# A change to a kernel

A Trainium2 kernel in Tile for eight cores. Each change is traced through the code before it is run; then its result is given, and at the end why.

## The inputs

From the reference program:

~~~python
kernel_name = 'mk_seq_postln_d1_jaxref_r8_20e676'
_drawn_inputs = setup_float32
def setup_float32(seed: int=0):
    np.random.seed(seed)
    _w = jnp.asarray
    def _L0_attn_setup():
        import jax, jax.numpy as jnp
        import numpy as np
        N_HEAD = 32
        ROPE_BASE = 10000.0
        def _rope_cos_sin(T, n_elem, dtype):
            theta = 1.0 / ROPE_BASE ** (jnp.arange(0, n_elem, 2, dtype=dtype) / n_elem)
            seq_idx = jnp.arange(T, dtype=dtype)
            idx_theta = jnp.outer(seq_idx, theta)
            idx_theta2 = jnp.concatenate([idx_theta, idx_theta], axis=-1)
            return (jnp.cos(idx_theta2), jnp.sin(idx_theta2))
        def _apply_rope(x, cos, sin):
            d2 = x.shape[-1] // 2
            rot = jnp.concatenate([-x[..., d2:], x[..., :d2]], axis=-1)
            return x * cos + rot * sin
        key = jax.random.key(0)
        k1, k2, k3, k4 = jax.random.split(key, 4)
        B, T, C = (1, 256, 512)
        s_in = 1.0 / np.sqrt(C)
        return {'x': jax.random.normal(k1, (B, T, C), jnp.float32), 'w_attn': jax.random.normal(k2, (3 * C, C), jnp.float32) * s_in, 'w_proj': jax.random.normal(k3, (C, C), jnp.float32) * s_in, 'adapter_wte': jax.random.normal(k4, (10, C), jnp.float32), 'gating': jnp.ones((1,), jnp.float32)}
    _L0_attn_in = _L0_attn_setup()
    def _L0_ffn_setup():
        import jax, jax.numpy as jnp
        import numpy as np
        TOP_K = 2
        SCALING = 32.0 / 64.0
        key = jax.random.key(0)
        ks = jax.random.split(key, 6)
        Bsz, S, Din, Dout, R, E = (4, 256, 512, 512, 64, 16)
        x = jax.random.normal(ks[0], (Bsz, S, Din), dtype=jnp.float32)
        base_w = jax.random.normal(ks[1], (Dout, Din), dtype=jnp.float32) * 0.02
        base_b = jax.random.normal(ks[2], (Dout,), dtype=jnp.float32) * 0.02
        A = jax.random.normal(ks[3], (R, Din), dtype=jnp.float32) * (1.0 / np.sqrt(Din))
        B = jax.random.normal(ks[4], (E, Dout, R), dtype=jnp.float32) * 0.02
        router_w = jax.random.normal(ks[5], (E, Din), dtype=jnp.float32) * 0.02
        return {'x': x, 'base_w': base_w, 'base_b': base_b, 'A': A, 'B': B, 'router_w': router_w}
    _L0_ffn_in = _L0_ffn_setup()
    _d = {'L0_attn_x': _L0_attn_in['x'], 'L0_attn_w_attn': _L0_attn_in['w_attn'], 'L0_attn_w_proj': _L0_attn_in['w_proj'], 'L0_attn_adapter_wte': _L0_attn_in['adapter_wte'], 'L0_attn_gating': _L0_attn_in['gating'], 'L0_ffn_base_w': _L0_ffn_in['base_w'], 'L0_ffn_base_b': _L0_ffn_in['base_b'], 'L0_ffn_A': _L0_ffn_in['A'], 'L0_ffn_B': _L0_ffn_in['B'], 'L0_ffn_router_w': _L0_ffn_in['router_w']}
    _x0 = _d['L0_attn_x']
    _d['L0_attn_x'] = jax.random.normal(jax.random.fold_in(jax.random.key(0), 1), (2, 1024, 512), dtype=_x0.dtype)
    del _x0
    return _d
def setup_float32(seed=0):
    import zlib
    import numpy as np
    out = dict(_drawn_inputs(seed))
    spreads = {}
    factors = {'L0_ffn_base_b': 3.179}
    for name, (base, spread) in spreads.items():
        noise = np.random.default_rng([zlib.crc32(name.encode()), seed]).standard_normal(out[name].shape)
        drawn = base * np.exp(spread * noise) if base else spread * noise
        out[name] = jnp.asarray(drawn.astype(out[name].dtype))
    for name, factor in factors.items():
        out[name] = (out[name] * factor).astype(out[name].dtype)
    return out
def setup_inputs():
    return {k: jnp.asarray(v).astype(jnp.bfloat16) for k, v in setup_float32(0).items()}
~~~

## The kernel

This version passes the check below.

~~~python
import numpy as np
import ml_dtypes
import concourse.bass as bass
from concourse import mybir
from concourse.libnrt import (
    PhysicalAddress,
    get_dma_mask_from_physical,
    logical_to_physical_core_id,
)
BF = mybir.dt.bfloat16
F32 = mybir.dt.float32
I32 = mybir.dt.int32
U32 = mybir.dt.uint32
AF = mybir.ActivationFunctionType
ALU = mybir.AluOpType
AX = mybir.AxisListType
ET = mybir.EngineType
GROUPS = [list(range(8))]
BLOCKS = [(0, 512), (512, 512)]
CHUNKS = [(0, 512, 0), (512, 512, 1)]
LIMIT = 280.0 * 280.0
NEG = -1.0e30
WARM = 8
KEEP = 2
def input_shard_spec():
    return {"L0_attn_x": ("core_a", None, None)}
def _np_bf(a):
    return np.ascontiguousarray(a).astype(ml_dtypes.bfloat16)
def _constants():
    eye = np.eye(128, dtype=np.float32)
    rot = np.zeros((128, 256), np.float32)
    for h in range(8):
        for d in range(16):
            rot[16 * h + d, 32 * h + d] = 1.0
            if d < 8:
                rot[16 * h + d + 8, 32 * h + 16 + d] = -1.0
            else:
                rot[16 * h + d - 8, 32 * h + 16 + d] = 1.0
    dupsum = np.zeros((128, 128), np.float32)
    sumonly = np.zeros((128, 128), np.float32)
    duptop = np.zeros((128, 128), np.float32)
    for j in range(4):
        for d in range(16):
            for s in (0, 16):
                for t in (0, 16):
                    dupsum[32 * j + d + s, 32 * j + d + t] = 1.0
                sumonly[32 * j + d + s, 32 * j + d] = 1.0
                duptop[32 * j + d, 32 * j + d + s] = 1.0
    ones32 = np.zeros((128, 32), np.float32)
    for j in range(4):
        ones32[32 * j : 32 * j + 32, 8 * j : 8 * j + 8] = 1.0
    kk, qq = np.meshgrid(np.arange(128), np.arange(128), indexing="ij")
    mneg = np.where(kk > qq, NEG, 0.0)
    early = np.concatenate([eye, rot, dupsum, ones32, 0.5 * ones32], axis=1)
    selv = np.zeros((2, 128, 128), np.float32)
    for g in range(2):
        for j in range(4):
            for d in range(16):
                selv[g, 32 * j + d, 16 * (4 * g + j) + d] = 1.0
    lsel = np.zeros((2, 128, 8), np.float32)
    for g in range(2):
        for j in range(4):
            lsel[g, 32 * j + 16, 4 * g + j] = 1.0
    amask = np.zeros((128, 4), np.float32)
    for j in range(4):
        amask[32 * j : 32 * j + 32, j] = 1.0
    vmask = np.zeros((128, 128), np.float32)
    for h in range(8):
        vmask[10 * h : 10 * h + 10, 16 * h : 16 * h + 16] = 1.0
    late = np.concatenate(
        [selv[0], selv[1], lsel[0], lsel[1], amask, vmask, duptop, sumonly, mneg], axis=1
    )
    theta = 1.0 / 10000.0 ** (np.arange(0, 16, 2) / 16.0)
    ang = np.outer(np.arange(1024), theta)
    ang = np.concatenate([ang, ang], axis=1)
    tab = np.concatenate([np.cos(ang).T, np.sin(ang).T], axis=0)
    tab = np.concatenate([tab] * 4, axis=0)
    f = np.zeros((128, 21), np.float32)
    f[:, 0] = 1e-5
    f[:, 1] = ((np.arange(128) % 32) < 16).astype(np.float32)
    f[:, 2] = ((np.arange(128) % 32) == 16).astype(np.float32)
    f[:, 3] = ((np.arange(128) % 32) == 17).astype(np.float32)
    f[:, 4:20] = np.arange(16)[None, :]
    f[:, 20] = f[:, 3] * NEG
    return _np_bf(early), _np_bf(late), _np_bf(tab), f
def kernel(tc, ins, outs):
    nc = tc.nc
    with tc.sbuf_pool(name="sb", bufs=1) as pool, tc.sbuf_pool(name="rot", bufs=2) as rot, tc.psum_pool(
        name="ps", bufs=1
    ) as pp:
        with tc.manual_schedule(engines={ET.PE, ET.Activation, ET.DVE, ET.Pool, ET.SP}):
            _body(tc, nc, ins, outs, pool, rot, pp)
class Lane:
    def __init__(self, *gens):
        self.q = list(gens)
        self.kind = None
    def add(self, *gens):
        self.q.extend(gens)
    def _next(self):
        while self.q:
            try:
                self.kind = next(self.q[0])
                return
            except StopIteration:
                self.q.pop(0)
                self.kind = None
    def early(self):
        if self.kind == "A":
            self._next()
    def step(self):
        if self.kind != "A":
            self._next()
    def drain(self):
        while self.q:
            self._next()
def _body(tc, nc, ins, outs, pool, rot, pp):
    PE, ACT, DVE, PO, SP = nc.tensor, nc.scalar, nc.vector, nc.gpsimd, nc.sync
    c_early, c_late, c_tab, c_f = _constants()
    NE, NL = c_early.shape[1], c_late.shape[1]
    d_early = nc.inline_tensor(c_early, name="c_early")
    d_late = nc.inline_tensor(c_late, name="c_late")
    d_tab = nc.inline_tensor(c_tab, name="c_tab")
    d_f = nc.inline_tensor(c_f, name="c_f")
    d_mbig = nc.inline_tensor(
        _np_bf(np.where(np.arange(896)[None, :] - 384 > np.arange(128)[:, None], NEG, 0.0)), name="c_mbig"
    )
    x = ins["L0_attn_x"]
    w = ins["L0_attn_w_attn"]
    NC = len(CHUNKS)
    cst = pool.tile([128, NE], BF, name="cst")
    cl = pool.tile([128, NL], BF, name="cl")
    tab = pool.tile([128, 1024], BF, name="tab")
    mbig = pool.tile([128, 896], BF, name="mbig")
    cf = pool.tile([128, 21], F32, name="cf")
    xt = pool.tile([128, 8, 512], BF, name="xt")
    wn = pool.tile([128, 3, 512], BF, name="wn")
    wte = pool.tile([10, 512], BF, name="wte")
    gat = pool.tile([128, 1], BF, name="gat")
    xres = pool.tile([128, NC, 512], BF, name="xres")
    w2n = pool.tile([128, 4, 128], BF, name="w2n")
    bn = pool.tile([128, 4, 2, 64], BF, name="bn")
    arn = pool.tile([128, 512], BF, name="arn")
    rtn = pool.tile([16, 512], BF, name="rtn")
    biasb = pool.tile([128, 512], BF, name="biasb")
    SP.dma_start(out=cst[:], in_=d_early[:, :])
    for i in range(2):
        (ACT if i == 0 else SP).dma_start(out=xt[:, 2 * i : 2 * i + 2, :],
                                          in_=x[0, 256 * i : 256 * i + 256, :].rearrange("(t p) c -> p t c", p=128))
    pid_s = nc.partition_id(engines=[ET.SP, ET.Activation, ET.DVE])
    hg = pid_s % 4
    ACT.dma_start(
        out=wn[:],
        in_=w.rearrange("(s o) c -> o s c", s=3)[bass.ds(hg * 128, 128), :, :],
    )
    ACT.dma_start(out=tab[:], in_=d_tab[:, :])
    ACT.dma_start(out=cf[:], in_=d_f[:, :])
    SP.dma_start(out=wte[:], in_=ins["L0_attn_adapter_wte"][:, :])
    SP.dma_start(out=cl[:], in_=d_late[:, :])
    SP.dma_start(out=xt[:, 4:8, :], in_=x[0, 512:1024, :].rearrange("(t p) c -> p t c", p=128))
    SP.dma_start(out=gat[:], in_=ins["L0_attn_gating"][:].partition_broadcast(128))
    col = bass.ds(hg * 128, 128)
    with tc.If(pid_s < 4) as cmp:
        SP.dma_start(out=w2n[:], in_=ins["L0_attn_w_proj"].rearrange("(t p) c -> p t c", p=128)[:, :, col])
    with cmp.Else():
        SP.dma_start(out=w2n[:], in_=ins["L0_ffn_base_w"].rearrange("(t p) c -> p t c", p=128)[:, :, col])
    for e in range(2):
        SP.dma_start(
            out=bn[:, :, e, :],
            in_=ins["L0_ffn_B"][bass.ds(pid_s * 2 + e, 1), :, :].rearrange("e (t p) r -> p (e t) r", p=128),
        )
    SP.dma_start(out=arn[0:64, :], in_=ins["L0_ffn_A"][:, :])
    SP.dma_start(out=arn[64:128, :], in_=ins["L0_ffn_A"][:, :])
    SP.dma_start(out=rtn[:], in_=ins["L0_ffn_router_w"][:, :])
    for ci, (c0, cn, _) in enumerate(CHUNKS):
        T = cn // 4
        SP.dma_start(out=xres[:T, ci, :], in_=x[0, bass.ds(hg * T + c0, T), :])
    ident = cst[:, 0:128]
    o = 128
    rotm = cst[:, o : o + 256]; o += 256
    dupsum = cst[:, o : o + 128]; o += 128
    ones_q = cst[:, o : o + 32]; o += 32
    ones_k = cst[:, o : o + 32]; o += 32
    selv = [cl[:, 0:128], cl[:, 128:256]]
    lsel = [cl[:, 256:264], cl[:, 264:272]]
    o = 272
    amask = cl[:, o : o + 4]; o += 4
    vmask = cl[:, o : o + 128]; o += 128
    duptop = cl[:, o : o + 128]; o += 128
    sumonly = cl[:, o : o + 128]; o += 128
    mneg = cl[:, o : o + 128]; o += 128
    eps = cf[:, 0:1]
    mcol = cf[:, 1:2]
    ocol = cf[:, 2:3]
    hcol = cf[:, 3:4]
    hbig = cf[:, 20:21]
    iota16 = cf[:, 4:20]
    warm = pool.tile([128, 1], F32, name="warm")
    wz = pool.tile([128, 512], BF, name="wz")
    DVE.memset(warm[:], 1.0)
    DVE.memset(wz[:], 0.0)
    ACT.preload_act_table_set("natural_log_exp_and_others")
    xT = pool.tile([128, 4, 1024], BF, name="xT")
    wqT = pool.tile([128, 4, 256], BF, name="wqT")
    wkT = pool.tile([128, 4, 256], BF, name="wkT")
    wvT = pool.tile([128, 4, 128], BF, name="wvT")
    qa = [pool.tile([128, 1024], BF, name=f"qa{g}") for g in range(2)]
    ka = [pool.tile([128, 1024], BF, name=f"ka{g}") for g in range(2)]
    kd = [pool.tile([128, 1024], BF, name=f"kd{g}") for g in range(2)]
    odiag = [pool.tile([128, 1024], BF, name=f"odiag{g}") for g in range(2)]
    for g in range(2):
        PO.memset(odiag[g][:], 0.0)
    vaug = pool.tile([128, 8, 8, 32], BF, name="vaug")
    PO.memset(vaug[:, :, :, 16:32], 1.0)
    nmax = pool.tile([128, 1], F32, name="nmax")
    PO.memset(nmax[:], 0.0)
    acol = [pool.tile([128, 1], F32, name=f"acol{b}") for b in range(2)]
    for b in range(2):
        PO.memset(acol[b][:], 1.0)
    SP.dma_start(out=mbig[:], in_=d_mbig[:, :])
    SP.dma_start(out=biasb[:], in_=ins["L0_ffn_base_b"][:].partition_broadcast(128))
    wteT = pool.tile([128, 4, 8, 10], BF, name="wteT")
    akb = [[pool.tile([128, 4, 10], BF, name=f"akb{b}{g}") for g in range(2)] for b in range(2)]
    avb = pool.tile([80, 128], BF, name="avb")
    oa = pool.tile([128, 1024], BF, name="oa")
    wsh = pool.tile([128, 1024], BF, name="wsh")
    wall = pool.tile([128, 8, 1024], BF, name="wall")
    AT = pool.tile([128, 4, 128], BF, name="AT")
    RT = pool.tile([128, 4, 16], BF, name="RT")
    gbuf = [pool.tile([128, 8, 512], BF, name=f"gbuf{c}") for c in range(NC)]
    ysend = [pool.tile([128, 8, cn // 4], BF, name=f"ysend{c}") for c, (_, cn, _) in enumerate(CHUNKS)]
    yrecv = [pool.tile([128, 8, cn // 4], BF, name=f"yrecv{c}") for c, (_, cn, _) in enumerate(CHUNKS)]
    for gb in gbuf:
        PO.memset(gb[:], 0.0)
    wpT = lambda i: wall[:, i, 0:512]
    bwT = lambda i: wall[:, 4 + i, 0:512]
    BT = lambda p: wall[:, p, 512:1024]
    slots = {"a": 0, "b": 1, "f": 2, "n": 0}
    def at(bank, cols, dtype, name):
        n = cols if dtype == F32 else 2 * cols
        return pp.tile([128, n], dtype, name=f"{name}{bank}{'' if dtype == F32 else 'h'}", offset=bank * 2048)
    def mt(dtype=F32):
        return at(7, 512, dtype, "m")
    def ot(dtype=F32):
        return at(6, 512, dtype, "o")
    def st(dtype=F32):
        slots["n"] = (slots["n"] + 1) % 3
        return at(2 * slots["n"], 1024, dtype, "s")
    def f0(dtype=F32):
        return at(2 * slots["f"], 512, dtype, "f")
    def f1(dtype=F32):
        return at(2 * slots["f"] + 1, 512, dtype, "f")
    def warmup(n, al=None):
        t = (al or mt)()
        for _ in range(n):
            PE.matmul(t[:, 0:512], lhsT=wz[:, 0:128], rhs=wz[:], start=True, stop=True)
    def prep_w():
        for s, dst in ((1, wkT), (0, wqT)):
            t = st()
            for kt in range(4):
                PE.matmul(t[:, kt * 256 : kt * 256 + 256], lhsT=wn[:, s, kt * 128 : kt * 128 + 128],
                          rhs=rotm, start=True, stop=True)
            DVE.tensor_copy(dst[:, 0:2, :].rearrange("p a b -> p (a b)"), t[:, 0:512])
            ACT.copy(dst[:, 2:4, :].rearrange("p a b -> p (a b)"), t[:, 512:1024])
    def prep_wv(al):
        t = al(BF)
        for kt in range(4):
            PE.transpose(t[:, kt * 128 : kt * 128 + 128], wn[:, 2, kt * 128 : kt * 128 + 128], ident)
        DVE.tensor_copy(wvT[:].rearrange("p a b -> p (a b)"), t[:, 0:512])
    def xtrans(bi, al, act):
        c0, cn = BLOCKS[bi]
        t0 = c0 // 128
        for half in range(2):
            t = al(BF)
            tt = t[:, 0:1024].rearrange("p (k i c) -> p k i c", k=4, i=2)
            for i in range(2):
                for kt in range(4):
                    PE.transpose(tt[:, kt, i, :], xt[:, t0 + 2 * half + i, kt * 128 : kt * 128 + 128], ident)
            dst = xT[:, :, c0 + 256 * half : c0 + 256 * half + 256]
            src = tt.rearrange("p k i c -> p k (i c)")
            if act == 2:
                ACT.copy(dst, src)
            elif act:
                ACT.copy(dst[:, 2:4], src[:, 2:4])
                DVE.tensor_copy(dst[:, 0:2], src[:, 0:2])
            else:
                DVE.tensor_copy(dst, src)
            yield
    flags = {}
    def proj_qk(bi, al, al2, first):
        c0, cn = BLOCKS[bi]
        sq = [rot.tile([128, 512], BF, name=f"sq{i}") for i in range(4)]
        kc = [rot.tile([128, 512], BF, name=f"kc{g}") for g in range(2)]
        def raw(wT, dst, off, g, s):
            t = al()
            for kt in range(4):
                PE.matmul(t[:, 0:cn], lhsT=wT[:, kt, g * 128 : g * 128 + 128],
                          rhs=xT[:, kt, c0 : c0 + cn], start=kt == 0, stop=kt == 3)
            if first:
                ACT.activation(s[:, 0:cn], t[:, 0:cn], AF.Square)
            DVE.tensor_tensor(out=dst[:, off : off + cn], in0=t[:, 0:cn], in1=tab[:, c0 : c0 + cn], op=ALU.mult)
            if not first:
                DVE.tensor_tensor(out=s[:, 0:cn], in0=dst[:, off : off + cn], in1=dst[:, off : off + cn], op=ALU.mult)
        def fold(g):
            t = al2()
            PE.matmul(t[:, 0:cn], lhsT=dupsum, rhs=kc[g][:, 0:cn], start=True, stop=True)
            if first:
                ACT.copy(ka[g][:, c0 : c0 + cn], t[:, 0:cn])
                DVE.tensor_copy(kd[g][:, c0 : c0 + cn], t[:, 0:cn])
            else:
                DVE.tensor_copy(ka[g][:, c0 : c0 + cn], t[:, 0:cn])
                PO.tensor_copy(kd[g][:, c0 : c0 + cn], ka[g][:, c0 : c0 + cn])
        raw(wkT, kc[0], 0, 0, sq[2])
        yield
        raw(wkT, kc[1], 0, 1, sq[3])
        fold(0)
        yield
        raw(wqT, qa[0], c0, 0, sq[0])
        fold(1)
        yield
        raw(wqT, qa[1], c0, 1, sq[1])
        yield
        o = ones_k if first else ones_q
        return sq, o, o
    def vproj(bi, al, act=False):
        c0, cn = BLOCKS[bi]
        t0, nt = c0 // 128, cn // 128
        t = al()
        for i in range(nt):
            for kt in range(4):
                PE.matmul(t[:, i * 128 : i * 128 + 128], lhsT=xT[:, kt, c0 + i * 128 : c0 + i * 128 + 128],
                          rhs=wvT[:, kt, :], start=kt == 0, stop=kt == 3)
        (ACT.copy if act else DVE.tensor_copy)(vaug[:, t0 : t0 + nt, :, 0:16], t[:, 0:cn].rearrange("p (t h d) -> p t h d", t=nt, h=8))
        yield
    def bound(bi, al, sqs):
        sq, oq, ok = sqs
        c0, cn = BLOCKS[bi]
        DVE.memset(nmax[0:64, :], 0.0)
        t = al()
        for i in range(4):
            PE.matmul(t[32 * i : 32 * i + 32, 0:cn], lhsT=oq if i < 2 else ok, rhs=sq[i][:, 0:cn], start=True, stop=True)
        mx = rot.tile([128, 1], F32, name="mx")
        DVE.tensor_reduce(out=mx[:], in_=t[:, 0:cn], axis=AX.X, op=ALU.max)
        nb = rot.tile([128, 1], BF, name="nb")
        DVE.tensor_tensor(out=nb[:], in0=nmax[:], in1=mx[:], op=ALU.max)
        DVE.tensor_copy(nmax[:], nb[:])
        yield
        t = al(BF)
        PE.transpose(t[0:1, 0:128], nb[:], ident)
        m2 = rot.tile([1, 2], F32, name="m2")
        DVE.tensor_reduce(out=m2[:], in_=t[0:1, 0:128].rearrange("p (a b) -> p a b", a=2), axis=AX.X, op=ALU.max)
        flag = rot.tile([1, 1], I32, name="flag")
        DVE.tensor_scalar(out=flag[:], in0=m2[:, 0:1], scalar1=m2[:, 1:2], scalar2=LIMIT, op0=ALU.mult, op1=ALU.is_gt)
        if bi:
            DVE.tensor_tensor(out=flag[:], in0=flag[:], in1=flags[bi - 1][:], op=ALU.max)
        flags[bi] = flag
        yield
    def adapter_prep(mt):
        t = mt(BF)
        for kt in range(4):
            PE.transpose(t[:, kt * 10 : kt * 10 + 10], wte[:, kt * 128 : kt * 128 + 128], ident[0:10, 0:10])
        DVE.tensor_copy(wteT[:], t[:, 0:40].rearrange("p (k a) -> p k a", k=4).unsqueeze(2).to_broadcast([128, 4, 8, 10]))
        gatf = pool.tile([128, 1], F32, name="gatf")
        DVE.tensor_copy(gatf[:], gat[:])
        yield
        t = mt()
        for g in range(2):
            for kt in range(4):
                PE.matmul(t[:, g * 10 : g * 10 + 10], lhsT=wkT[:, kt, g * 128 : g * 128 + 128],
                          rhs=wteT[:, kt, 0, :], start=kt == 0, stop=kt == 3)
        for kt in range(4):
            PE.matmul(t[0:80, 128:256], lhsT=wteT[:, kt, :, :].rearrange("p a b -> p (a b)"), rhs=wvT[:, kt, :],
                      start=kt == 0, stop=kt == 3)
        akt = pool.tile([128, 20], BF, name="akt")
        DVE.tensor_copy(akt[:], t[:, 0:20])
        DVE.scalar_tensor_tensor(out=avb[:], in0=t[0:80, 128:256], scalar=gatf[0:80, :], in1=vmask[0:80, :],
                                 op0=ALU.mult, op1=ALU.mult)
        yield
        t = mt()
        PE.matmul(t[:, 0:20], lhsT=duptop, rhs=akt[:], start=True, stop=True)
        for b, g in ((0, 0), (0, 1), (1, 0), (1, 1)):
            DVE.scalar_tensor_tensor(out=akb[b][g][:], in0=t[:, g * 10 : g * 10 + 10].unsqueeze(1).to_broadcast([128, 4, 10]),
                                     scalar=acol[b][:], in1=amask.unsqueeze(2).to_broadcast([128, 4, 10]),
                                     op0=ALU.mult, op1=ALU.mult)
        yield
    def adapter_block(bi, mt, evac=False):
        c0, cn = BLOCKS[bi]
        t0, nt = c0 // 128, cn // 128
        t = mt()
        pa = rot.tile([128, 4, 8, 10], F32, name="pa")
        mx = rot.tile([128, 4, 8], F32, name="amx")
        for i in range(nt):
            for g in range(2):
                PE.matmul(t[:, i * 80 + g * 40 : i * 80 + g * 40 + 40],
                          lhsT=qa[g][:, c0 + i * 128 : c0 + i * 128 + 128],
                          rhs=akb[bi][g][:].rearrange("p a b -> p (a b)"), start=True, stop=True)
        v = t[:, 0 : nt * 80].rearrange("p (t h k) -> p t h k", t=nt, h=8)
        if evac:
            DVE.tensor_copy(pa[:, 0:nt], v)
            v = pa[:, 0:nt]
            yield
        DVE.tensor_reduce(out=mx[:, 0:nt], in_=v, axis=AX.X, op=ALU.max)
        DVE.tensor_tensor(out=pa[:, 0:nt], in0=v, in1=mx[:, 0:nt].unsqueeze(3).to_broadcast([128, nt, 8, 10]), op=ALU.subtract)
        yield "A"
        pe_ = rot.tile([128, 4, 8, 10], BF, name="pe_")
        ACT.activation(pe_[:, 0:nt].rearrange("p t h k -> p (t h k)"), pa[:, 0:nt].rearrange("p t h k -> p (t h k)"),
                       AF.Exp, scale=1.0 / float(np.sqrt(512.0)))
        yield
        sm = rot.tile([128, 4, 8], F32, name="asm")
        DVE.tensor_reduce(out=sm[:, 0:nt], in_=pe_[:, 0:nt], axis=AX.X, op=ALU.add)
        DVE.reciprocal(sm[:, 0:nt], sm[:, 0:nt])
        pn = rot.tile([128, 4, 8, 10], BF, name="pn")
        DVE.tensor_tensor(out=pn[:, 0:nt], in0=pe_[:, 0:nt], in1=sm[:, 0:nt].unsqueeze(3).to_broadcast([128, nt, 8, 10]), op=ALU.mult)
        yield
        t = mt(BF)
        for i in range(nt):
            PE.transpose(t[0:80, i * 128 : i * 128 + 128], pn[:, i].rearrange("p h k -> p (h k)"), ident)
        paT = rot.tile([80, 512], BF, name="paT")
        DVE.tensor_copy(paT[:, 0:cn], t[0:80, 0:cn])
        yield
        t = mt()
        PE.matmul(t[:, 0:cn], lhsT=avb[:], rhs=paT[:, 0:cn], start=True, stop=True)
        DVE.tensor_copy(oa[:, c0 : c0 + cn], t[:, 0:cn])
        oadone.add(bi)
        yield
    def wprep(mt):
        t = mt(BF)
        for ot in range(4):
            PE.transpose(t[:, ot * 128 : ot * 128 + 128], w2n[:, ot, :], ident)
            PE.transpose(t[:, 512 + ot * 128 : 512 + ot * 128 + 128], bn[:, ot].rearrange("p e r -> p (e r)"), ident)
        DVE.tensor_copy(wsh[:], t[:])
        with tc.collective(replica_groups=GROUPS, shared_outs=[wall[:]], sems=1, alternate_barrier_sems=True) as cc:
            (r,) = cc.sems
            inc = cc.remote_dma_broadcast_einops(wall[:], wsh[:], remote_sem=r, repeat="R p f -> S p R f")
            cc.wait_inc(r, inc, acquire=[wall[:]])
        yield
        t = mt(BF)
        for it in range(4):
            PE.transpose(t[:, it * 128 : it * 128 + 128], arn[:, it * 128 : it * 128 + 128], ident)
        for it in range(4):
            PE.transpose(t[:, 512 + it * 16 : 512 + it * 16 + 16], rtn[:, it * 128 : it * 128 + 128], ident[0:16, 0:16])
        DVE.tensor_copy(AT[:].rearrange("p a b -> p (a b)"), t[:, 0:512])
        DVE.tensor_copy(RT[:].rearrange("p a b -> p (a b)"), t[:, 512:576])
        yield
    def guard(bi):
        c0, cn = BLOCKS[bi]
        t0, nt = c0 // 128, cn // 128
        rv = nc.values_load(flags[bi][0:1, 0:1], skip_runtime_bounds_check_because="the flag is 0 or 1")
        with tc.If(rv > 0):
            DVE.tensor_copy(acol[bi][:], mcol)
            for g in range(2):
                t = st()
                PE.matmul(t[:, 0:cn], lhsT=sumonly, rhs=qa[g][:, c0 : c0 + cn], start=True, stop=True)
                DVE.tensor_scalar(out=qa[g][:, c0 : c0 + cn], in0=t[:, 0:cn], scalar1=hcol, scalar2=None, op0=ALU.add)
                DVE.tensor_scalar(out=ka[g][:, 0 : c0 + cn], in0=ka[g][:, 0 : c0 + cn], scalar1=mcol, scalar2=ocol,
                                  op0=ALU.mult, op1=ALU.add)
                DVE.tensor_scalar(out=kd[g][:, c0 : c0 + cn], in0=kd[g][:, c0 : c0 + cn], scalar1=0.0, scalar2=hbig,
                                  op0=ALU.mult, op1=ALU.add)
            with tc.For_i(0, nt, 1) as i:
                off = i * 128 + c0
                qi = rot.tile([128, 2, 128], BF, name="g_qi", bufs=1)
                ki = rot.tile([128, 2, 128], BF, name="g_ki", bufs=1)
                qh = rot.tile([128, 2, 4, 128], BF, name="g_qh", bufs=1)
                vi = rot.tile([128, 8, 32], BF, name="g_vi", bufs=1)
                mi = rot.tile([128, 512], BF, name="g_mi", bufs=1)
                mp = rot.tile([128, 2, 4, 32], BF, name="g_mp", bufs=1)
                mq = rot.tile([128, 1], F32, name="g_mq", bufs=1)
                am = amask.unsqueeze(2).to_broadcast([128, 4, 128])
                for g in range(2):
                    DVE.tensor_copy(qi[:, g, :], qa[g][:, bass.ds(off, 128)])
                    DVE.tensor_copy(ki[:, g, :], ka[g][:, bass.ds(off, 128)])
                    DVE.tensor_tensor(out=qh[:, g], in0=qi[:, g, :].unsqueeze(1).to_broadcast([128, 4, 128]), in1=am, op=ALU.mult)
                DVE.tensor_copy(vi[:], vaug[:, bass.ds(i + t0, 1), :, :].rearrange("p a h d -> p (a h) d"))
                DVE.tensor_copy(mi[:], mbig[:, bass.ds(384 - i * 128, 512)])
                DVE.memset(mp[:], 0.0)
                for h in range(8):
                    g, j = h // 4, h % 4
                    t = st()
                    for s in range(0, c0 + cn, 512):
                        own = s == c0
                        PE.matmul(t[:, s : s + 512], lhsT=qh[:, g, j, :], rhs=ka[g][:, s : s + 512], start=True, stop=not own)
                        if own:
                            PE.matmul(t[:, s : s + 512], lhsT=ident, rhs=mi[:], start=False, stop=True)
                    DVE.tensor_reduce(out=mq[:], in_=t[:, 0 : c0 + cn], axis=AX.X, op=ALU.max)
                    DVE.tensor_scalar(out=mp[:, g, j, 16:17], in0=mq[:], scalar1=-1.0, scalar2=None, op0=ALU.mult)
                for g in range(2):
                    t = st()
                    PE.matmul(t[:, 0:128], lhsT=ident, rhs=qi[:, g, :], start=True, stop=False)
                    PE.matmul(t[:, 0:128], lhsT=mp[:, g].rearrange("p a b -> p (a b)"), rhs=ident, start=False, stop=True)
                    DVE.tensor_copy(qi[:, g, :], t[:, 0:128])
                    DVE.tensor_copy(qa[g][:, bass.ds(off, 128)], qi[:, g, :])
                    DVE.tensor_tensor(out=qh[:, g], in0=qi[:, g, :].unsqueeze(1).to_broadcast([128, 4, 128]), in1=am, op=ALU.mult)
                    t = st()
                    PE.matmul(t[:, 0:512], lhsT=ki[:, g, :], rhs=qh[:, g].rearrange("p a b -> p (a b)"), start=True, stop=False)
                    for j in range(4):
                        PE.matmul(t[:, j * 128 : j * 128 + 128], lhsT=ident, rhs=mneg, start=False, stop=j == 3)
                    pd = rot.tile([128, 4, 128], BF, name="g_pd", bufs=1)
                    ACT.activation(pd[:].rearrange("p a b -> p (a b)"), t[:, 0:512], AF.Exp, scale=0.25)
                    t = st()
                    for j in range(4):
                        PE.matmul(t[:, j * 128 : j * 128 + 128], lhsT=vi[:, 4 * g : 4 * g + 4, :].rearrange("p a b -> p (a b)"),
                                  rhs=pd[:, j, :], start=True, stop=True)
                    for j in range(4):
                        DVE.tensor_copy(odiag[g][32 * j : 32 * j + 32, bass.ds(off, 128)],
                                        t[32 * j : 32 * j + 32, j * 128 : j * 128 + 128])
    def units(ci):
        c0, cn, _ = CHUNKS[ci]
        t0, nt = c0 // 128, cn // 128
        segs = [(t0 + i, i * 128, cn - i * 128) for i in range(nt)]
        if t0:
            segs = [(0, 0, cn)] + segs + [(kt, 0, cn) for kt in range(1, t0)]
        out, cur, used = [], [], 0
        for kt, q0, n in segs:
            while n:
                diag = kt >= t0 and q0 == (kt - t0) * 128
                m = min(128 if diag else n, 512 - used)
                cur.append((kt, q0, m, used, diag))
                q0, n, used = q0 + m, n - m, used + m
                if used == 512:
                    out.append((512, cur))
                    cur, used = [], 0
        if cur:
            out.append((used, cur))
        return out
    def idle_mm(n, t):
        for _ in range(n):
            PE.matmul(t[:, 0:512], lhsT=wz[:, 0:128], rhs=wz[:], start=False, stop=False)
    opened = [False]
    osb = {}
    oadone = set()
    obs = [None]
    pend = []
    def s_unit(ci, g, b):
        c0 = CHUNKS[ci][0]
        slots["b"], slots["f"] = slots["f"], slots["b"]
        S = [at(2 * slots["a"], 1024, F32, "s"), at(2 * slots["b"], 1024, F32, "s")]
        nseg = len(b[1])
        for i, (kt, q0, n, col, diag) in enumerate(b[1]):
            lk = kd if diag else ka
            for pr in range(2):
                for hh in range(2):
                    j = 2 * pr + hh
                    PE.matmul(S[pr][:, hh * 512 + col : hh * 512 + col + n],
                              lhsT=lk[g][32 * j : 32 * j + 32, kt * 128 : kt * 128 + 128],
                              rhs=qa[g][32 * j : 32 * j + 32, c0 + q0 : c0 + q0 + n],
                              start=i == 0, stop=i == nseg - 1, tile_position=(32 * j, 0))
        return S
    def exp_unit(S, b):
        P = [rot.tile([128, 2, 512], BF, name=f"P{pr}", bufs=4) for pr in range(2)]
        for pr in range(2):
            ACT.activation(P[pr][:, :, 0 : b[0]], S[pr][:].rearrange("p (a b) -> p a b", a=2)[:, :, 0 : b[0]],
                           AF.Exp, scale=0.25)
            for kt, q0, n, col, diag in b[1]:
                if diag:
                    v = P[pr][:, :, col : col + 128]
                    PO.affine_select(out=v, in_=v, pattern=[[0, 2], [1, 128]], base=0, channel_multiplier=-1,
                                     compare_op=ALU.is_ge, fill=0.0)
        return P
    def pv_unit(ci, g, b, P, first, last):
        cn = CHUNKS[ci][1]
        ns = len(b[1])
        opened[0] = not last
        if first:
            obs[0] = ot()
        obank = obs[0]
        for si, (kt, q0, n, col, diag) in enumerate(b[1]):
            for j in range(4):
                PE.matmul(obank[32 * j : 32 * j + 32, q0 : q0 + n], lhsT=vaug[:, kt, 4 * g + j, :],
                          rhs=P[j // 2][:, j % 2, col : col + n], start=first and si == 0, stop=last and si == ns - 1,
                          tile_position=(0, 32 * j))
        if last:
            ob = rot.tile([128, 512], BF, name=f"ob{g}")
            c0 = CHUNKS[ci][0]
            DVE.tensor_tensor(out=ob[:, 0:cn], in0=obank[:, 0:cn], in1=odiag[g][:, c0 : c0 + cn], op=ALU.add)
            osb[ci, g] = ob
    def attention(ci, lanes, flush=False):
        bl = units(ci)
        for g in range(2):
            for bi, b in enumerate(bl):
                S = s_unit(ci, g, b)
                for ln in lanes:
                    ln.early()
                P = exp_unit(S, b)
                if opened[0]:
                    idle_mm(KEEP if ci else 1, obs[0])
                for ln in lanes:
                    ln.step()
                if len(pend) > 1:
                    pv_unit(*pend.pop(0))
                pend.append((ci, g, b, P, bi == 0, bi == len(bl) - 1))
        if flush:
            while pend:
                pv_unit(*pend.pop(0))
    def normalize(ci, al, al2):
        c0, cn, _ = CHUNKS[ci]
        T = cn // 4
        nt = cn // 128
        tl = al()
        for i in range(nt):
            for g in range(2):
                PE.matmul(tl[:, i * 8 : i * 8 + 8], lhsT=osb[ci, g][:, i * 128 : i * 128 + 128], rhs=lsel[g],
                          start=g == 0, stop=g == 1)
        rl = rot.tile([128, 4, 8], F32, name="rl")
        DVE.reciprocal(rl[:, 0:nt].rearrange("p a b -> p (a b)"), tl[:, 0 : nt * 8])
        rx = rot.tile([128, 4, 8, 16], BF, name="rx")
        DVE.tensor_copy(rx[:, 0:nt], rl[:, 0:nt].unsqueeze(3).to_broadcast([128, nt, 8, 16]))
        if ci < NC - 1:
            yield
        tv = al2()
        for g in range(2):
            PE.matmul(tv[:, 0:cn], lhsT=selv[g], rhs=osb[ci, g][:, 0:cn], start=g == 0, stop=g == 1)
        yv = rot.tile([128, 512], BF, name="yv")
        (ACT.copy if ci == NC - 1 else DVE.tensor_copy)(yv[:, 0:cn], tv[:, 0:cn])
        yield
        while CHUNKS[ci][2] not in oadone:
            yield
        tr = al()
        for i in range(nt):
            PE.matmul(tr[:, i * 128 : i * 128 + 128], lhsT=rx[:, i].rearrange("p a b -> p (a b)"), rhs=ident,
                      start=True, stop=True)
        DVE.tensor_tensor(out=yv[:, 0:cn], in0=tr[:, 0:cn], in1=yv[:, 0:cn], op=ALU.mult)
        for half in range(2):
            DVE.tensor_tensor(out=ysend[ci][:, 4 * half : 4 * half + 4, :].rearrange("p a b -> p (a b)"),
                              in0=yv[:, 0:cn], in1=oa[:, c0 : c0 + cn], op=ALU.add)
        with tc.collective(replica_groups=GROUPS, shared_outs=[yrecv[ci][:]], sems=1, alternate_barrier_sems=True) as cc:
            (r,) = cc.sems
            inc = cc.remote_dma_broadcast_einops(yrecv[ci][:], ysend[ci][:].rearrange("p a b -> p (a b)"), remote_sem=r,
                                                 rearrange="R p (S t) -> S p R t")
            cc.wait_inc(r, inc, acquire=[yrecv[ci][:]])
        for _ in range(2 if ci < NC - 1 else 1):
            yield
    def layernorm(t, T, out, pre):
        st_ = rot.tile([128, 1, 6], F32, name=pre + "st")
        DVE.bn_stats(out=st_[:T, 0, :], in_=t)
        mv = rot.tile([128, 2], F32, name=pre + "mv")
        DVE.bn_aggr(out=mv[:T], in_=st_[:T])
        yield "A"
        rs = rot.tile([128, 1], F32, name=pre + "rs")
        ACT.activation(rs[:T], mv[:T, 1:2], AF.Ln, bias=eps[:T])
        ACT.activation(rs[:T], rs[:T], AF.Exp, scale=-0.5)
        yield
        DVE.tensor_scalar(out=out, in0=t, scalar1=mv[:T, 0:1], scalar2=rs[:T], op0=ALU.subtract, op1=ALU.mult)
    def tail(ci, al, sh, sh2):
        c0, cn, _ = CHUNKS[ci]
        T = cn // 4
        ys = rot.tile([128, 4, 128], BF, name="ys")
        bsel = (pid_s // 4) * 4
        DVE.tensor_copy(ys[:, :, 0:T], yrecv[ci][:, bass.ds(bsel, 4), :])
        if ci < NC - 1:
            yield
        t = al()
        PE.matmul(t[:T, 0:512], lhsT=ident[0:T, 0:T], rhs=xres[:T, ci, :], start=True, stop=False)
        if ci == NC - 1:
            idle_mm(6, t)
        for i in range(4):
            PE.matmul(t[:T, 0:512], lhsT=ys[:, i, 0:T], rhs=wpT(i), start=False, stop=i == 3)
        if ci == NC - 1:
            warmup(6, sh2)
        else:
            yield
        x1 = rot.tile([128, 512], BF, name="x1")
        yield from layernorm(t[:T, 0:512], T, x1[:T], "a")
        x1b = rot.tile([128, 512], BF, name="x1b")
        PO.tensor_tensor(out=x1b[:T], in0=x1[:T], in1=biasb[:T], op=ALU.add)
        yield
        t = sh(BF)
        for i in range(4):
            PE.transpose(t[:, i * T : i * T + T], x1[:T, i * 128 : i * 128 + 128], ident[0:T, 0:T])
        x1T = rot.tile([128, 4, 128], BF, name="x1T")
        DVE.tensor_copy(x1T[:, :, 0:T], t[:, 0 : 4 * T].rearrange("p (a b) -> p a b", a=4))
        yield
        t = sh()
        if ci == NC - 1:
            warmup(1, sh2)
        for i in range(4):
            PE.matmul(t[:T, 0:16], lhsT=x1T[:, i, 0:T], rhs=RT[:, i, :], start=i == 0, stop=i == 3)
        last = ci == NC - 1
        th = sh2() if last else t
        for i in range(4):
            PE.matmul(th[:, 128 : 128 + T], lhsT=AT[:, i, :], rhs=x1T[:, i, 0:T], start=i == 0, stop=i == 3)
        lo = t[:, 0:16]
        if not last:
            lo = rot.tile([128, 16], F32, name="lo")
            DVE.tensor_copy(lo[:T], t[:T, 0:16])
        m8 = rot.tile([128, 8], F32, name="m8")
        DVE.max(out=m8[:T], in_=lo[:T])
        i8 = rot.tile([128, 8], U32, name="i8")
        if last:
            DVE.max_index(out=i8[:T], in_max=m8[:T], in_values=lo[:T])
        nm = rot.tile([128, 1], F32, name="nm")
        DVE.tensor_scalar(out=nm[:T], in0=m8[:T, 0:1], scalar1=-1.0, scalar2=None, op0=ALU.mult)
        if ci < NC - 1:
            h2 = rot.tile([128, 128], BF, name="h2")
            DVE.tensor_copy(h2[:, 0:T], t[:, 128 : 128 + T])
        yield "A"
        ex = rot.tile([128, 16], F32, name="ex")
        zz = rot.tile([128, 1], F32, name="zz")
        ACT.activation(ex[:T], lo[:T], AF.Exp, bias=nm[:T], accum_out=zz[:T])
        if last:
            h2 = rot.tile([128, 128], BF, name="h2")
            ACT.copy(h2[:, 0:T], th[:, 128 : 128 + T])
        if not last:
            DVE.max_index(out=i8[:T], in_max=m8[:T], in_values=lo[:T])
        i2 = rot.tile([128, 2], F32, name="i2")
        DVE.tensor_copy(i2[:T], i8[:T, 0:2])
        mk = rot.tile([128, 16], F32, name="mk")
        DVE.tensor_scalar(out=mk[:T], in0=iota16[:T], scalar1=i2[:T, 0:1], scalar2=None, op0=ALU.is_equal)
        DVE.scalar_tensor_tensor(out=mk[:T], in0=iota16[:T], scalar=i2[:T, 1:2], in1=mk[:T], op0=ALU.is_equal, op1=ALU.add)
        s12 = rot.tile([128, 1], F32, name="s12")
        DVE.scalar_tensor_tensor(out=ex[:T], in0=ex[:T], scalar=1.0, in1=mk[:T], op0=ALU.mult, op1=ALU.mult,
                                 accum_out=s12[:T])
        DVE.tensor_scalar(out=zz[:T], in0=zz[:T], scalar1=1e-6, scalar2=s12[:T], op0=ALU.mult, op1=ALU.add)
        comb = rot.tile([128, 16], BF, name="comb")
        DVE.reciprocal(zz[:T], zz[:T])
        DVE.tensor_scalar(out=comb[:T], in0=ex[:T], scalar1=zz[:T], scalar2=0.5, op0=ALU.mult, op1=ALU.mult)
        mm = [(x1T[:, i, 0:T], bwT(i)) for i in range(4)] + [(ident[0:T, 0:T], x1b[:T, :])]
        tz = al()
        for i, (l, r) in enumerate(mm):
            if i == 3 and not last:
                yield
            PE.matmul(tz[:T, 0:512], lhsT=l, rhs=r, start=i == 0, stop=False)
        if last:
            idle_mm(3, tz)
        yield
        ut = rot.tile([128, 8, 128], BF, name="ut")
        for p0 in range(0, 8, 4):
            t = (sh if p0 == 0 else sh2)()
            for p in range(4):
                for e in range(2):
                    k = 2 * (p0 + p) + e
                    PE.matmul(t[64 * e : 64 * e + 64, p * T : p * T + T], lhsT=comb[:T, k : k + 1].to_broadcast([T, 64]),
                              rhs=ident[0:T, 0:T], start=True, stop=True, tile_position=(0, 64 * e))
            DVE.tensor_tensor(out=ut[:, p0 : p0 + 4, 0:T], in0=t[:, 0 : 4 * T].rearrange("p (a b) -> p a b", a=4),
                              in1=h2[:, 0:T].unsqueeze(1).to_broadcast([128, 4, T]), op=ALU.mult)
            if p0 == 0 and not last:
                yield
        if last:
            yield
            idle_mm(2, tz)
        for p in range(8):
            PE.matmul(tz[:T, 0:512], lhsT=ut[:, p, 0:T], rhs=BT(p), start=False, stop=p == 7)
            if p in (3, 7) and not last:
                yield
        t = tz
        x2 = rot.tile([128, 512], BF, name="x2")
        yield from layernorm(t[:T, 0:512], T, x2[:T], "b")
        gb = gbuf[ci]
        with tc.collective(replica_groups=GROUPS, shared_outs=[gb[:]], sems=1, alternate_barrier_sems=True) as cc:
            (r,) = cc.sems
            for arm in tc.SwitchCoreId([ET.Pool], n=128):
                rank = arm.logical % 8
                base = arm.logical - rank
                me = int(arm) % 128
                tgt = logical_to_physical_core_id(base, arm.node_id_4)
                pa = PhysicalAddress.from_phys(tgt, node_id=arm.node_id_4)
                cc.remote_dma(gb[:T, rank, :], x2[:T, :], remote_sem=r, pid=pa.pnc, routing_id=pa.rid,
                              dma_engine_mask=get_dma_mask_from_physical(me, tgt))
                if rank == 0:
                    inc = sum(
                        bin(get_dma_mask_from_physical(logical_to_physical_core_id(base + q, arm.node_id_4), tgt)).count("1")
                        for q in range(8)
                    )
                    cc.wait_inc(r, inc, acquire=[gb[:]])
        for b in range(2):
            (SP if b == 0 or ci < NC - 1 else ACT).dma_start(
                out=outs[0][b, c0 : c0 + cn, :].rearrange("(j p) c -> p j c", p=T),
                in_=gb[:T, 4 * b : 4 * b + 4, :],
            )
        yield
    def run(gen):
        while True:
            try:
                next(gen)
            except StopIteration as e:
                return e.value
    def idle(n):
        for _ in range(n):
            yield
    warmup(WARM)
    run(xtrans(0, st, 1))
    prep_w()
    sqs = run(proj_qk(0, st, st, True))
    b0 = bound(0, st, sqs)
    next(b0)
    prep_wv(mt)
    xg = xtrans(1, st, 2)
    next(xg)
    run(b0)
    run(xg)
    run(vproj(0, st, True))
    guard(0)
    def block1():
        sqs = yield from proj_qk(1, f0, f1, False)
        yield from bound(1, f0, sqs)
    la = Lane(block1())
    lb = Lane(vproj(1, mt), wprep(mt), adapter_prep(mt), adapter_block(0, mt), adapter_block(1, f1, True))
    attention(0, [la, lb])
    idle_mm(3, obs[0])
    while pend:
        pv_unit(*pend.pop(0))
    la.drain()
    lb._next()
    warmup(2, f1)
    guard(1)
    lt = Lane(normalize(0, f0, f1), tail(0, mt, f0, f1))
    attention(1, [lb, lt], flush=True)
    lb.drain()
    lb = lt
    nz = normalize(1, st, st)
    next(nz)
    next(nz)
    lb._next()
    lb._next()
    run(nz)
    lc = Lane(tail(1, ot, st, st))
    while lb.q or lc.q:
        lc._next()
        lb._next()
~~~

## The check

Each version is built for the chip and then run in the instruction-level simulator with its race detector on. The run must end, and the outputs must be finite and agree with the reference within bounds. A version can fail by a data race, a semaphore race, a deadlock, NaN or inf, wrong values, a read of memory that it has not written, or a refusal by the build. The simulator fills memory that was never written with NaN and refuses most reads of bytes that still belong to an earlier tile. Tile gives a tile its slot at its first write; tiles of one tag take their slots in the order in which the code first writes them, while other ready work may be reordered; a deadlock over slots is found when the kernel is built.

## Change 1, to the kernel above

~~~diff
--- before.py
+++ after.py
@@ -254,18 +254,19 @@
         for _ in range(n):
             PE.matmul(t[:, 0:512], lhsT=wz[:, 0:128], rhs=wz[:], start=True, stop=True)
     def prep_w():
-        for s, dst in ((1, wkT), (0, wqT)):
-            t = st()
-            for kt in range(4):
-                PE.matmul(t[:, kt * 256 : kt * 256 + 256], lhsT=wn[:, s, kt * 128 : kt * 128 + 128],
-                          rhs=rotm, start=True, stop=True)
-            DVE.tensor_copy(dst[:, 0:2, :].rearrange("p a b -> p (a b)"), t[:, 0:512])
-            ACT.copy(dst[:, 2:4, :].rearrange("p a b -> p (a b)"), t[:, 512:1024])
-    def prep_wv(al):
-        t = al(BF)
-        for kt in range(4):
-            PE.transpose(t[:, kt * 128 : kt * 128 + 128], wn[:, 2, kt * 128 : kt * 128 + 128], ident)
-        DVE.tensor_copy(wvT[:].rearrange("p a b -> p (a b)"), t[:, 0:512])
+        for s, dst, n in ((1, wkT, 0), (0, wqT, 2)):
+            for half in range(2):
+                t = at(n + half, 512, F32, "s")
+                for kt in range(2):
+                    PE.matmul(t[:, kt * 256 : kt * 256 + 256],
+                              lhsT=wn[:, s, (2 * half + kt) * 128 : (2 * half + kt) * 128 + 128],
+                              rhs=rotm, start=True, stop=True)
+                (ACT.copy if half else DVE.tensor_copy)(dst[:, 2 * half : 2 * half + 2, :].rearrange("p a b -> p (a b)"), t[:])
+            if s:
+                tv = mt(BF)
+                for kt in range(4):
+                    PE.transpose(tv[:, kt * 128 : kt * 128 + 128], wn[:, 2, kt * 128 : kt * 128 + 128], ident)
+        return tv
     def xtrans(bi, al, act):
         c0, cn = BLOCKS[bi]
         t0 = c0 // 128
@@ -277,8 +278,8 @@
                     PE.transpose(tt[:, kt, i, :], xt[:, t0 + 2 * half + i, kt * 128 : kt * 128 + 128], ident)
             dst = xT[:, :, c0 + 256 * half : c0 + 256 * half + 256]
             src = tt.rearrange("p k i c -> p k (i c)")
-            if act == 2:
-                ACT.copy(dst, src)
+            if act == 3:
+                (DVE.tensor_copy if half else ACT.copy)(dst, src)
             elif act:
                 ACT.copy(dst[:, 2:4], src[:, 2:4])
                 DVE.tensor_copy(dst[:, 0:2], src[:, 0:2])
@@ -321,6 +322,28 @@
         yield
         o = ones_k if first else ones_q
         return sq, o, o
+    def block0():
+        cn = BLOCKS[0][1]
+        sq = [rot.tile([128, 512], BF, name=f"sq{i}") for i in range(4)]
+        kc = [rot.tile([128, 512], BF, name=f"kc{g}") for g in range(2)]
+        res = []
+        for n, (wT, g, s) in enumerate(((wkT, 0, 2), (wkT, 1, 3), (wqT, 0, 0), (wqT, 1, 1))):
+            t = st()
+            for kt in range(4):
+                PE.matmul(t[:, 0:cn], lhsT=wT[:, kt, g * 128 : g * 128 + 128], rhs=xT[:, kt, 0:cn], start=kt == 0, stop=kt == 3)
+            ACT.activation(sq[s][:], t[:, 0:cn], AF.Square)
+            if n < 3:
+                DVE.tensor_tensor(out=kc[g][:] if n < 2 else qa[0][:, 0:cn], in0=t[:, 0:cn], in1=tab[:, 0:cn], op=ALU.mult)
+        for g in range(2):
+            tk = at(2 * g + 2, 512, F32, "s")
+            PE.matmul(tk[:], lhsT=dupsum, rhs=kc[g][:], start=True, stop=True)
+            ACT.copy(ka[g][:, 0:cn], tk[:])
+            PO.tensor_copy(kd[g][:, 0:cn], ka[g][:, 0:cn])
+        b0 = bound(0, mt, (sq, ones_k, ones_k))
+        next(b0)
+        DVE.tensor_tensor(out=qa[1][:, 0:cn], in0=t[:, 0:cn], in1=tab[:, 0:cn], op=ALU.mult)
+        run(vproj(0, ot, True))
+        run(b0)
     def vproj(bi, al, act=False):
         c0, cn = BLOCKS[bi]
         t0, nt = c0 // 128, cn // 128
@@ -777,16 +800,10 @@
             yield
     warmup(WARM)
     run(xtrans(0, st, 1))
-    prep_w()
-    sqs = run(proj_qk(0, st, st, True))
-    b0 = bound(0, st, sqs)
-    next(b0)
-    prep_wv(mt)
-    xg = xtrans(1, st, 2)
-    next(xg)
-    run(b0)
-    run(xg)
-    run(vproj(0, st, True))
+    tv = prep_w()
+    ACT.copy(wvT[:].rearrange("p a b -> p (a b)"), tv[:, 0:512])
+    block0()
+    run(xtrans(1, st, 3))
     guard(0)
     def block1():
         sqs = yield from proj_qk(1, f0, f1, False)
~~~

### Trace

1. The hunks in order.
 - `prep_w`: two 1024-column tiles become four 512-column tiles through `at(n + half, 512, F32, "s")`, in banks 0, 1, 2, 3 with names s0 to s3. The V-weight transposes go into `tv = mt(BF)`, bank 7, and `tv` is returned. `prep_wv` disappears.
 - `xtrans`: mode 2 becomes mode 3, with half 0 on ACT and half 1 on DVE.
 - `block0`: new. It projects q and k, folds into `tk` (banks 2 and 4), runs `bound` in bank 7, makes a late `qa[1]`, and runs `vproj` in bank 6.
 - Main sequence: the calls are rewired. No semaphore or collective is touched, and no SBUF tile name or size is added.

2. Names. `block0` uses `bound`, `vproj` and `run`, all defined later in `_body`. They are closure names, and `block0()` is called after `def run`, so they are bound by then. `ot` is the bank-6 helper; the loop variable `ot` in `wprep` is local there. `proj_qk` remains for block 1, and `prep_wv` has no caller left. `xtrans` is called only with act 1 and 3: act 1 falls to `elif act`, act 3 meets the new branch.

3. Slots by hand. `slots["n"]` starts at 0. `xtrans(0, st, 1)` takes n=1 (s2h, banks 2-3) and n=2 (s4h, banks 4-5). `prep_w` does not advance the counter. In `block0`, trip 0 gets n=0 (s0, banks 0-1), trip 1 s2, trip 2 s4, trip 3 s0 again. The final `xtrans(1, st, 3)` gets s2h and s4h.

4. `prep_w` bounds: `kt` is 0 or 1, so the columns are 0:256 and 256:512 of a 2048-byte bank. For half 1 the `lhsT` columns are 256:384 and 384:512 of `wn`, which matches the old kt 2 and 3. The destination `dst[:, 2 * half : 2 * half + 2, :]` flattens to 512, equal to `t[:]`. Does the second `start=True` spoil the first product? The Trainium skill's PSUM page says that it clears bits and leaves data, and each product is a single matmul, so both survive.

5. Is an old tile displaced too early in `prep_w`? s2 and s3 lie over s2h from the transposes, whose last readers are the ACT and DVE copies inside `xtrans`, earlier in the code. s0 is read by DVE before s1 is written, and s1 by ACT before the next trip's tile. Even if tag s0 were sized to its maximum of 4096 bytes and covered bank 1, its release would depend only on earlier instructions. No cycle forms.

6. Same tag, two widths: s0, s2 and s4 now appear as [128, 512] and as [128, 1024]. Is that refused? A tag's slot is sized to the maximum of its tiles, so differing shapes are a supported case. The widest, s4 at 8192 bytes, ends at 12288, where bank 6 begins. Overlap of differently named tiles at fixed offsets is already needed by f4 and f5 against s4. How the explicit offset combines with the maximum is not printed; a small doubt remains.

7. `tv` in bank 7: the earlier occupant is the warmup tile m7, written by PE and read by nobody. The transposes fill 512 BF16 columns in aligned pairs, and `ACT.copy(wvT..., tv[:, 0:512])` reads exactly those. The next `mt()` is in `bound`, after that copy, so no reader finds its bytes taken.

8. `block0` trips. Trip 0: wkT group 0, `sq[2]`, `kc[0]`. Trip 1: group 1, `sq[3]`, `kc[1]`. Trip 2: wqT group 0, `sq[0]`, `qa[0]`. Trip 3: `sq[1]` only; its product with `tab` is postponed. The assignment agrees with `raw(...)` in `proj_qk`, and `bound` reads `sq[0..1]` as q and `sq[2..3]` as k. Both weights were ones_k there for `first=True`, so `(sq, ones_k, ones_k)` is the same triple.

9. The postponed read: does `t`, in s0, survive until `qa[1]` is formed? Between trip 3 and that line come `tk` in banks 2 and 4 and the `bound` tile in bank 7. Nothing writes bank 0 or 1. The fold uses `tk`, not `t`, and `bound` has its own local `t`, so the name also still means trip 3's tile. ACT's Square and the DVE product both read it, and they are two engines on one bank; the tracker for same-bank pairs orders them.

10. Fold: g=0 takes s2, whose prior tile (trip 1) ended with the `kc[1]` product; g=1 takes s4, whose prior tile (trip 2) ended with the `qa[0]` product. `ka` is written by ACT from PSUM. `PO.tensor_copy(kd..., ka...)` is SBUF to SBUF, so GpSimd touches no PSUM. Both are BF16, so `kd` holds what a direct copy would have given.

11. `bound(0, mt, ...)`: the four matmuls write partitions 32i to 32i+31 over 512 columns, and the reduce reads all 128 partitions. Different quadrants keep the four `start=True` independent. Its second half takes m7h after the reduce on m7, transposes into `[0:1, 0:128]`, and sets `flags[0]`. `run(b0)` finishes this before `guard(0)` loads the flag.

12. `vproj(0, ot, True)`: o6 is 512 columns, four groups of 128, each finished before the next group starts. `wvT` was written by ACT in the main sequence and `xT[:, :, 0:512]` by `xtrans(0)`. Bank 6 is next taken by `obs[0] = ot()` in attention, after ACT's copy; its first PV matmul has `start=True`, so leftover bits from `vproj` are cleared before any accumulation.

13. Moved reads. `guard(0)` needs `qa`, `ka`, `kd` and `vaug` for block 0: all are written in `block0`. Block 1's `xT` is written by the last `xtrans`, before `block1` runs. Its source `src` and `dst` are both [128, 4, 256], legal for ACT and DVE reading PSUM.

14. Weighing. No fault has been followed to a failure. The riskiest new access is the late read of trip 3's `t`; it closes because `tk = at(2 * g + 2, 512, F32, "s")` and `bound(0, mt, ...)` stay out of banks 0 and 1. The remaining doubt is a build refusal over one tag with two widths at a fixed offset. The forecast is a pass.

Verdict before the run: it passes the check (chance of passing: 85 in 100).

### Result

The version passed the check.

## Why change 1 passed

A near version deadlocked:

~~~text
concourse.bass_interp.DeadlockException: Deadlock detected!
Tile s0_279 (needed by I-280, InstMatmult from kernel.py::339) is waiting for a slot of tag 'offset=0 bytes=2048 bufs=1 align_bytes=32' of pool 'ps' (bufs=1); live tiles on the bytes of that tag's free slots: s0_273.
If tiles on the same bytes must be live at the same time, give one of them other bytes, for example with offset= or a larger ring window.
Core 0, ins I-281, InstTensorCopy from kernel.py::340 deadlocked waiting for instruction I-280, InstMatmult from kernel.py::339 to complete in instruction I-281
[cut]
~~~

From that version to this one:

~~~diff
--- before.py
+++ after.py
@@ -255,5 +255,5 @@
             PE.matmul(t[:, 0:512], lhsT=wz[:, 0:128], rhs=wz[:], start=True, stop=True)
     def prep_w():
-        for s, dst, n in ((1, wkT, 4), (0, wqT, 2)):
+        for s, dst, n in ((1, wkT, 0), (0, wqT, 2)):
             for half in range(2):
                 t = at(n + half, 512, F32, "s")
@@ -336,5 +336,5 @@
                 DVE.tensor_tensor(out=kc[g][:] if n < 2 else qa[0][:, 0:cn], in0=t[:, 0:cn], in1=tab[:, 0:cn], op=ALU.mult)
         for g in range(2):
-            tk = at(2 * g, 512, F32, "s")
+            tk = at(2 * g + 2, 512, F32, "s")
             PE.matmul(tk[:], lhsT=dupsum, rhs=kc[g][:], start=True, stop=True)
             ACT.copy(ka[g][:, 0:cn], tk[:])
~~~

The easiest place to break was trip 3 of `block0`: its `t = st()` lands in banks 0-1, and its last read, the `qa[1]` product, is issued on DVE only after `next(b0)`. The fold tiles must therefore avoid those banks. `tk = at(2 * g + 2, 512, F32, "s")` takes banks 2 and 4, whose earlier tiles (trips 1 and 2) had their last DVE read before the fold.

The near version had `tk = at(2 * g, 512, F32, "s")`, so g=0 asked for bank 0. The message says s0_279 waits for the slot at offset=0 while s0_273 is live. That is trip 3's `t`: the only other earlier tile on bank 0 is trip 0's, which had to give up the same slot before trip 3's could be written. That tile is released only by the late `qa[1]` product. On DVE the product stands behind `bound`'s `tensor_reduce`, which needs `bound`'s matmuls. On PE those stand behind the `tk` matmul, which is I-280. That closes the cycle; I-281, the `ACT.copy` that the message lists, stands outside it and only waits for I-280.

The deciding rule comes from the message: a tile gets no slot while another tile on those bytes is live. The in-order queues come from the kernel's `tc.manual_schedule(engines={ET.PE, ET.Activation, ET.DVE, ET.Pool, ET.SP})`, under which each listed engine keeps the code order. The other differing line, `(1, wkT, 4)` to `(1, wkT, 0)`, only moves earlier weight tiles that are copied out before the fold in code order.

On a chip. No chip run of this version is shown, and a pass in the simulator leaves that open.

The trace in hindsight. The forecast was right. Step 9 decided it: the `tk` tiles and `bound`'s tile leave banks 0 and 1 to trip 3's `t`.

Step 5 is false in "s0 is read by DVE before s1 is written": that is code order only; PE may fill bank 1 while DVE still reads bank 0, and bank 1 needs no wait for it.

Step 6 is false in "Same tag, two widths": the message gives the narrow tile's tag as `offset=0 bytes=2048`, whereas a 1024-column F32 tile is 4096 bytes, so the widths carry different tags and are matched by live bytes. The pass settles its doubt, repeated in step 14, about a refusal over two widths at one offset.

To carry over. When a PSUM tile's last read is postponed past later matmuls, check that no tile first written in between sits on its bytes; if `tc.manual_schedule` keeps PE and the reading engine in code order and the postponed read queues behind work that needs that tile's first write or a matmul behind it on PE, the slot wait becomes a cycle.
